# A change to a kernel

A Trainium2 kernel in raw Bass. Each change is traced through the code before it is run; then its result is given, and at the end why.

## The inputs

From the reference program:

~~~python
kernel_name = 'mk_conv_preact_d1_conv_nhwc384_839e98'
_drawn_inputs = setup_inputs
def setup_inputs(seed: int = 0):
    np.random.seed(seed)
    _w = jnp.asarray
    def _rec_inputs():
        import jax
        import jax.numpy as jnp
        _gk = jax.random.key(seed)
        x = -0.000357 + 1 * jax.random.normal(jax.random.fold_in(_gk, 1), (16, 56, 56, 384), jnp.float32)
        return x
    x = _rec_inputs()
    def _L0_conv_setup():
        import jax, jax.numpy as jnp
        import numpy as np
        WS = 7
        HEADS = 12
        HEAD_DIM = 32
        EMBED = 384
        SHIFTED = True
        DISP = WS // 2
        N = WS * WS
        NEG = float('-inf')
        def _shift_masks():
            ul = np.zeros((N, N), np.float32)
            ul[-DISP * WS:, :-DISP * WS] = NEG
            ul[:-DISP * WS, -DISP * WS:] = NEG
            lr = np.zeros((WS, WS, WS, WS), np.float32)
            lr[:, -DISP:, :, :-DISP] = NEG
            lr[:, :-DISP, :, -DISP:] = NEG
            lr = lr.reshape(N, N)
            return (ul, lr)
        def _rel_indices():
            idx = np.array([[x, y] for x in range(WS) for y in range(WS)])
            rel = idx[None, :, :] - idx[:, None, :] + WS - 1
            return rel
        key = jax.random.key(seed)
        k1, k2, k3, k4, k5 = jax.random.split(key, 5)
        B, H, W = (16, 56, 56)
        x = jax.random.normal(k1, (B, H, W, EMBED), jnp.float32)
        w_qkv = jax.random.normal(k2, (3 * HEADS * HEAD_DIM, EMBED), jnp.float32) * 0.02
        pos_emb = jax.random.normal(k3, (2 * WS - 1, 2 * WS - 1), jnp.float32)
        w_out = jax.random.normal(k4, (EMBED, HEADS * HEAD_DIM), jnp.float32) * 0.02
        b_out = jax.random.normal(k5, (EMBED,), jnp.float32) * 0.02
        return {'x': x, 'w_qkv': w_qkv, 'pos_emb': pos_emb, 'w_out': w_out, 'b_out': b_out}
    _L0_conv_all = _L0_conv_setup()
    _L0_conv_in = {k: v for k, v in _L0_conv_all.items() if k in ('w_qkv', 'pos_emb', 'w_out', 'b_out', )}
    del _L0_conv_all
    return {
        "x": x,
        "L0_conv_w_qkv": _L0_conv_in["w_qkv"],
        "L0_conv_pos_emb": _L0_conv_in["pos_emb"],
        "L0_conv_w_out": _L0_conv_in["w_out"],
        "L0_conv_b_out": _L0_conv_in["b_out"],
    }
def setup_inputs(seed=0):
    import zlib
    import numpy as np
    out = dict(_drawn_inputs(seed))
    spreads = {}
    factors = {'L0_conv_b_out': 2.851}
    for name, (base, spread) in spreads.items():
        noise = np.random.default_rng([zlib.crc32(name.encode()), seed]).standard_normal(out[name].shape)
        drawn = base * np.exp(spread * noise) if base else spread * noise
        out[name] = jnp.asarray(drawn.astype(out[name].dtype))
    for name, factor in factors.items():
        out[name] = (out[name] * factor).astype(out[name].dtype)
    return out
~~~

## The kernel

This version passes the check below. Parts that the changes do not touch are left out, as marked.

~~~python
from contextlib import ExitStack
from dataclasses import dataclass
import numpy as np
import concourse.bass as bass
from concourse import mybir
B, H, W, C = 16, 56, 56, 384
WS, HEADS, HD = 7, 12, 32
DISP = WS // 2
N = WS * WS
NW = W // WS
ROWS = B * (H // WS)
PAIRS = NW // 2
PT = 2 * N
RT = NW * N
HH = HEADS // 2
PAD = 64
KC = C // 128
GROUPS = 32
GC = C // GROUPS
EPS = 1e-5
TALL = WS - DISP
BIG = 1e30
SP_, SLABS, ST = 112, 4, 7
# ... lines 24 to 31 stand in the diff
    CONST_AT[_name] = (_at, _at + _n)
    _at += _n
CONST_COLS = _at
BIAS_ROWS, MASK_ROWS, MAX_ROWS = (0, 64), (49, 50, 51, 125, 126), (52, 113)
def place(kind, r, wc):
# ... lines 37 to 39 left out
def constants():
    t = {n: np.zeros((128, k), np.float32) for n, k in CONSTS}
    t["ident"][:] = np.eye(128)
    pin = t["perm_in"].reshape(128, 2, PT)
    pout = t["perm_out"].reshape(128, 2, 128)
    for kind in range(2):
        for r in range(WS):
            for wc in range(2 * WS):
                w, c = divmod(wc, WS)
                pin[place(kind, r, wc), kind, w * N + r * WS + c] = 1
                pout[w * PAD + r * WS + c, kind, place(kind, r, wc)] = 1
        pads = [w * PAD + i for w in range(2) for i in range(N, PAD)]
        for n, p in enumerate(pads):
            pout[p, kind, PT + n] = 1
# ... lines 54 to 60 stand in the diff
        t["picks"][tok, at + N - 1 - tok] = 1
    for row, pattern in zip(MASK_ROWS, (np.ones(N), right, ~right, low, ~low)):
        t["patterns"][:N, row] = BIG * pattern
    t["own_head"][:] = 1
    for at in MAX_ROWS:
# ... lines 66 to 72 stand in the diff
            kind = 2 * bottom + edge
            rows[m[0], kind, :, N:] = -1
            for at in MAX_ROWS:
                for w in range(2):
                    rows[at + w * HH:at + (w + 1) * HH, kind, w, :] = -1
# ... lines 78 to 88 stand in the diff
    t["ones"][:] = 1.0
    return np.concatenate([t[n] for n, _ in CONSTS], axis=1)
def need(eng, sem, value):
    if isinstance(value, int) and value <= 0:
        return
    eng.wait_ge(sem, value)
# ... lines 95 to 98 left out
ROW_UNITS = [u for parts in FILL for part in parts for u in part]
STAT_KINDS = ("mean", "var")
FZ_MEAN, FZ_SPREAD, FZ = 6, 8, 21
MEAN_STEPS, ROOT_STEPS = FZ_SPREAD - 2, FZ - FZ_SPREAD - 1
BS_MADE, SC_MADE = 13, 17
# ... lines 104 to 107 left out
class Tick:
    image: object
    part: int
    @property
    def n(self):
        return self.image * PARTS + self.part
    @property
    def known(self):
        return isinstance(self.image, int)
# ... lines 117 to 123 left out
    def measures(self):
        return not (self.known and self.image == B - 1)
    @property
    def finishes(self):
        return self.part == STAT_PART and self.measures
    @property
    def back(self):
        return Tick(self.image, self.part - 1) if self.part else Tick(self.image - 1, PARTS - 1)
    @property
    def ahead_image(self):
        return self.image + (self.part + 1) // PARTS
def step_units(tk, k):
    first, second, third = ([u for u in part if u[0] != "x" or not tk.last] for part in FILL[k % 4])
# ... lines 137 to 143 stand in the diff
def unit_at(tk, k, kind, i):
    return len(units_in(tk, range(k))) + units_in(tk, [k]).index((kind, i))
def x_before(tk, k):
    return [(k - 1, u, c) for u, c in units_in(tk, [k - 1]) if u == "x"] if k else []
assert not any(u == "x" for u, _ in units_in(Tick(0, 0), [7]))
X_TICK = [next(k for k in range(4) if ("x", c) in units_in(Tick(0, 0), [k])) for c in range(KC)]
ROW_FIRST = PRO_UNITS - 13
# ... lines 151 to 155 left out
def build(nc, x, w_qkv, pos, w_out, b_out, const, y):
    fp32, f16, bf16, i32 = mybir.dt.float32, mybir.dt.float16, mybir.dt.bfloat16, mybir.dt.int32
    ALU, ACT, AX = mybir.AluOpType, mybir.ActivationFunctionType, mybir.AxisListType
# ... lines 159 to 161 left out
    with ctx:
        def sb(name, shape, dt):
            return ctx.enter_context(nc.sbuf_tensor(name, shape, dt))
        def sem(name):
            return ctx.enter_context(nc.semaphore(name))
        cst = sb("cst", [128, CONST_COLS], fp32)
        def const_of(name, rows=128):
            a, b = CONST_AT[name]
            return cst[0:rows, a:b]
# ... lines 171 to 177 stand in the diff
        wh = sb("wh", [128, KC, 3 * C], f16)
        wl = sb("wl", [128, KC, 3 * C], f16)
        woh = sb("woh", [128, KC, C], f16)
        wol = sb("wol", [128, KC, C], f16)
        brow = sb("brow", [1, C], fp32)
        bout = sb("bout", [PT, C], fp32)
        amax = sb("amax", [128, 3], fp32)
        gmax = sb("gmax", [128, 3], fp32)
        p2 = sb("p2", [128, 3], fp32)
# ... lines 187 to 189 left out
        bs = sb("bs", [128, N], fp32)
        bd = sb("bd", [128, N], fp32)
        bhi = sb("bhi", [128, N], f16)
        blo = sb("blo", [128, N], f16)
        bt = sb("bt", [128, 4, 128], f16)
# ... lines 195 to 201 stand in the diff
        red2 = sb("red2", [SP_, GROUPS], fp32)
        red3 = sb("red3", [SP_, GROUPS], fp32)
        red4 = sb("red4", [SP_, GROUPS], fp32)
        dev = sb("dev", [SP_, SLABS, 2, GROUPS], fp32)
# ... lines 206 to 214 left out
        xs = sb("xs", [PT, 2, PAIRS, C], fp32)
        xb = sb("xb", [PT, 8, C], fp32)
        xn = sb("xn", [128, 2, NW, N], fp32)
        xh = sb("xh", [128, 2, KC, NW, PAD], f16)
        xl = sb("xl", [128, 2, KC, NW, PAD], f16)
        qk = sb("qk", [128, 4, KC, RT], f16)
# ... lines 221 to 227 stand in the diff
        pf = sb("pf", [128, HEADS, N], fp32)
        ph = sb("ph", [128, HEADS, 2 * PAD], f16)
        pl = sb("pl", [128, HEADS, 2 * PAD], f16)
        rv = sb("rv", [128, HEADS], fp32)
        av = sb("av", [128, HEADS, HD], fp32)
        ath = sb("ath", [128, KC, PT], f16)
        atl = sb("atl", [128, KC, PT], f16)
        ps_sa = ctx.enter_context(nc.psum_tensor("ps_sa", [128, 2, 512], fp32))
# ... lines 236 to 238 left out
        ps_pj = [ctx.enter_context(nc.psum_tensor(f"ps_pj{i}", [128, 512], fp32)) for i in range(2)]
        rows_out = ps_sa[:, :, HH * N:(HH + 1) * N]
# ... lines 241 to 246 left out
        s_pre = sem("scalars_made")
        s_gmax = sem("maxima_spread")
        s_bias = sem("bias_tables_made")
# ... lines 250 to 254 left out
        s_stack = [sem("stacks_filled_even"), sem("stacks_filled_odd")]
        s_store = [sem(f"pair_stored_{i}") for i in range(8)]
        s_pj = sem("unit_in_psum")
        s_pjr = sem("unit_taken")
        s_hi = sem("high_part_written")
        s_xh = sem("x_high_written")
# ... lines 261 to 267 stand in the diff
        s_mw = sem("maxima_by_window")
        s_tp = sem("shift_rows_in_psum")
        s_tc = sem("shift_rows_taken")
        s_rb = sem("shift_rows_spread")
# ... lines 272 to 283 left out
        STACK = 12 * 16
        LOADS = (2 * 3 + 4) * 16
# ... lines 286 to 288 left out
        def hi_index(tk, k, kind, i):
            before = 10 + 20 * tk.n + 10 * (k // 4)
            return before + [u for u in ROW_UNITS if u[0] != "x"].index((kind, i))
        def x_units(tk, k, c):
            return 6 + 6 * tk.n + 3 * (k // 4) + c
# ... lines 294 to 297 left out
        def move_row(eng, dram_, tile_of, sems, pair, load, at):
            na, nb = TALL, DISP
            image, row_a, row_b = at
# ... lines 301 to 319 left out
        def rows_of(tk, odd):
# ... lines 321 to 325 left out
        def bias_kind(tk, odd, pair):
            edge = 1 if pair == PAIRS - 1 else 0
            return (2 if odd and tk.part == PARTS - 1 else 0) + edge
        block = ctx.enter_context(nc.Block())
        @block.sync
        def _(sp):
# ... lines 332 to 340 left out
            row = 2 * WS - 1
# ... lines 342 to 346 left out
            def load_row(tk, odd):
                at = rows_of(tk, odd)
# ... lines 349 to 363 left out
            def stack_row(b, done_units, free):
                reach(s_pjr, done_units)
                reach(s_st, free)
                for part, (kp, qp) in enumerate(((K_HIGH, Q_HIGH), (K_HIGH, Q_LOW), (K_LOW, Q_HIGH))):
                    to = slice(32 * part, 32 * part + 32)
                    for g in range(4):
                        sp.dma_start(stack[to, b, g, :, :, :],
                                     qk[32 * g:32 * g + 32, kp:qp + 1:qp - kp, :, :]).then_inc(s_stack[b], 16)
# ... lines 372 to 390 left out
            def store(t, tk, j):
# ... lines 392 to 394 left out
                at = rows_of(tk, j // 4)
                move_row(sp, y, xb[:, j, :], s_store[j], j % 4, False, at)
            def image(m):
                for part in range(PARTS):
                    step(Tick(m, part))
            for m in range(B):
                image(m)
# ... lines 402 to 406 left out
        def _(pool):
# ... lines 408 to 414 left out
            for w in range(2):
                nc.gpsimd.memset(ph[:, :, w * PAD + N:(w + 1) * PAD], 1.0).then_inc(s_init, 1)
            pool.wait_ge(s_pre, 3)
            nc.gpsimd.partition_all_reduce(gmax[:, :], amax[:, :], 128, RMAX).then_inc(s_gmax, 1)
            def x_low(unit, index, slot, b, c, used):
                pool.wait_ge(s_pjr, unit)
                pool.wait_ge(s_xh, index + 1)
                need(pool, s_pj, used)
                nc.gpsimd.tensor_tensor(xl[:, b, c, :, 0:N], xn[:, slot, :, :], xh[:, b, c, :, 0:N],
                                        ALU.subtract).then_inc(s_xl, 1)
            def residual(t, n, j):
                if j >= 8:
                    n, j = n + 1, j - 8
                pool.wait_ge(s_load[j // 4], LOADS * (n + 1))
                need(pool, s_store[j], STORES[j % 4] * n)
                nc.gpsimd.tensor_tensor(xb[:, j, :], xs[:, j // 4, j % 4, :], bout[:, :], ALU.add).then_inc(s_xb, 1)
            for c in range(KC):
# ... lines 432 to 438 stand in the diff
                pool.wait_ge(s_rb, t + 1)
                pool.wait_ge(s_xb, min(t + 5, 8 * (LAST + 1)) if isinstance(t, int) else t + 5)
                pool.wait_ge(s_xl, x_lows)
                pool.wait_ge(s_ph, t + 1)
                need(pool, s_pv, t)
                nc.gpsimd.tensor_tensor(pl[PAD:, :, PAD:PAD + N], pf[PAD:, :, :], ph[PAD:, :, PAD:PAD + N],
                                        ALU.subtract).then_inc(s_pl[1], 1)
            def x_lows(tk, k):
                for at, kind, c in x_before(tk, k):
                    odd = at // 4
                    x_low(unit_count(tk, at, kind, c), x_units(tk, at, c), (odd + c) % 2, odd, c, x_free(tk, odd))
            def step(tk):
                n = tk.n
                for k in range(8):
# ... lines 453 to 461 left out
                    nc.gpsimd.tensor_tensor(
                        rb[:, :, :, :], tq[:, :, :].unsqueeze(2).broadcast_to([128, 2, HH, N]),
                        const_of("own_head").unsqueeze(1).unsqueeze(3).broadcast_to([128, 2, HH, N]),
                        ALU.mult).then_inc(s_rb, 1)
            def image(m):
                for part in range(PARTS):
                    step(Tick(m, part))
            for m in range(B):
                image(m)
            split_probabilities(8 * (LAST + 1) - 1, 6 * LAST + 6)
        @block.scalar
        def _(act):
            def high(unit, kind, i, b, p_free, stack_sem, stack_need, bank):
                act.wait_ge(s_pj, unit)
                if kind == "v":
                    need(act, s_pv, p_free)
                    nc.scalar.activation(vh[:, b, i, :, 0:HD], ps_pj[bank][:, 0:C].rearrange("p (h d) -> p h d", h=HEADS),
                                         ACT.Copy).then_inc(s_hi, 1)
                else:
                    need(act, stack_sem, stack_need)
                    nc.scalar.activation(qk[:, K_HIGH if kind == "k" else Q_HIGH, i, :], ps_pj[bank][:, 0:RT],
                                         ACT.Copy).then_inc(s_hi, 1)
            def x_high(unit, slot, b, c, used):
                act.wait_ge(s_pjr, unit)
                need(act, s_pj, used)
# ... lines 487 to 497 left out
            def units(tk, k, part):
                base, n = units_before(tk), tk.n
                odd = k // 4
                for kind, i in step_units(tk, k)[part]:
                    j = unit_at(tk, k, kind, i)
                    if kind not in STAT_KINDS and kind != "x":
                        high(base + j + 1, kind, i, 1 - odd, 8 * n + 4 * odd - 4 + i + 1,
                             s_stack[odd], STACK * (n + 1), j % 2)
            def x_highs(tk, k):
                for at, kind, c in x_before(tk, k):
                    odd = at // 4
                    x_high(unit_count(tk, at, kind, c), (odd + c) % 2, odd, c, x_free(tk, odd))
            def step(tk):
                for k in range(8):
                    t = 8 * tk.n + k
# ... lines 513 to 523 left out
            def attended_high(t):
                act.wait_ge(s_at, t + 1)
                need(act, s_out, t)
                nc.scalar.activation(ath[:, :, :], at_out[:, :, 0:PT], ACT.Copy).then_inc(s_ah, 1)
            def shift_rows(t):
                act.wait_ge(s_tp, t + 1)
                need(act, s_rb, t)
                nc.scalar.activation(tq[:, :, :], rows_out, ACT.Copy).then_inc(s_tc, 1)
            def probabilities(t):
                act.wait_ge(s_st, t + 1)
                for w in range(2):
                    need(act, s_pl[w], t)
                nc.scalar.activation(pf[:, :, :].rearrange("p (a h) n -> p a (h n)", a=2), ps_st[:, :, 0:HH * N], ACT.Exp,
                                     scale=sc[:, 0:1])
                need(act, s_pv, t)
                for w in range(2):
                    rows = slice(w * PAD, (w + 1) * PAD)
# ... lines 541 to 544 left out
            act.wait_ge(s_pre, SC_MADE)
            def image(m):
# ... lines 547 to 556 left out
        def _(dve):
            made = [0]
            def pre(ins):
                made[0] += 1
                ins.then_inc(s_pre, 1)
                dve.wait_ge(s_pre, made[0])
# ... lines 563 to 567 left out
            nc.vector.memset(ps_sa[:, :, :], 0.0).then_inc(s_zero, 1)
# ... lines 569 to 571 left out
            nc.vector.tensor_reduce(amax[:, 0:1], wnat[:, :, :], AX.XY, ALU.max, apply_absolute_value=True).then_inc(s_pre, 1)
            nc.vector.tensor_reduce(amax[:, 1:2], wonat[:, :, :], AX.XY, ALU.max, apply_absolute_value=True).then_inc(s_pre, 1)
            nc.vector.tensor_reduce(amax[:, 2:3], bn[:, :], AX.X, ALU.max, apply_absolute_value=True).then_inc(s_pre, 1)
# ... lines 575 to 577 left out
            pre(nc.vector.tensor_scalar(p2[:, 0:2].bitcast(i32), gmax[:, 0:2].bitcast(i32), 0x7F800000, None, ALU.bitwise_and))
            pre(nc.vector.reciprocal(sg[:, 0:2], p2[:, 0:2]))
            pre(nc.vector.scalar_tensor_tensor(sc[:, 0:1], p2[:, 0:1], HD ** -0.5, p2[:, 0:1], ALU.mult, ALU.mult))
            pre(nc.vector.scalar_tensor_tensor(sc[:, 1:2], sg[:, 0:1], HD ** 0.5, sg[:, 0:1], ALU.mult, ALU.mult))
            pre(nc.vector.tensor_tensor(sc[:, 2:3], p2[:, 0:1], p2[:, 1:2], ALU.mult))
            pre(nc.vector.tensor_scalar(gmax[:, 2:3], gmax[:, 2:3], sc[:, 1:2], 2.0 ** -60, ALU.mult, ALU.max))
            pre(nc.vector.tensor_scalar(p2[:, 2:3].bitcast(i32), gmax[:, 2:3].bitcast(i32), 0x7F800000, None, ALU.bitwise_and))
            pre(nc.vector.reciprocal(sg[:, 2:3], p2[:, 2:3]))
            pre(nc.vector.tensor_scalar(bs[:, :], bn[:, :], sc[:, 1:2], None, ALU.mult))
            assert made[0] == BS_MADE
            pre(nc.vector.tensor_scalar(bd[:, :], bs[:, :], sg[:, 2:3], None, ALU.mult))
            pre(nc.vector.tensor_copy(bhi[:, :], bd[:, :]))
            pre(nc.vector.tensor_tensor(blo[:, :], bd[:, :], bhi[:, :], ALU.subtract))
            pre(nc.vector.tensor_copy(bt[:, :, :].rearrange("p a b -> p (a b)"), const_of("mask_rows")))
            for w in range(2):
                cols = slice(w * PAD, w * PAD + N)
                for part, at in ((bhi, 0), (blo, 64)):
                    nc.vector.tensor_copy(bt[at:at + N, :, cols],
                                          part[at:at + N, :].unsqueeze(1).broadcast_to([N, 4, N])).then_inc(s_bias, 1)
            for hh in range(2):
# ... lines 598 to 604 stand in the diff
                for c in range(KC):
                    for a in range(3 if kind == "w" else 1):
                        hi_, lo_ = (wh, wl) if kind == "w" else (woh, wol)
                        s = sg[:, 0:1] if kind == "w" else sg[:, 1:2]
                        cols = slice(a * C, (a + 1) * C)
                        dve.wait_ge(s_pj, u + 1)
                        nc.vector.tensor_scalar(hi_[:, c, cols], ps_pj[u % 2][:, 0:C], s, None, ALU.mult).then_inc(s_cast, 1)
                        dve.wait_ge(s_cast, u + 1)
# ... lines 613 to 622 stand in the diff
            def stat_sums():
                nc.vector.tensor_reduce(red1[:, :], st6[:, :, :, 1:5:3].rearrange("p s g e -> p g s e"), AX.XY,
                                        ALU.add).then_inc(s_fz, 1)
                nc.vector.tensor_reduce(red2[:, :], st6[:, :, :, 2:6:3].rearrange("p s g e -> p g s e"), AX.XY,
                                        ALU.add).then_inc(s_fz, 1)
            def stat_mean(unit, bank):
                dve.wait_ge(s_pj, unit)
                nc.vector.tensor_copy(meanb[:, :], ps_pj[bank][:, 0:GROUPS]).then_inc(s_pjr, 1)
            def stat_after_mean(slot, base, i):
                dve.wait_ge(s_fz, base + 2 + i)
                if i == 0:
                    ins = nc.vector.tensor_tensor(dev[:, :, :, :], st6[:, :, :, 1:5:3].rearrange("p s g e -> p s e g"),
                                                  meanb[0:SP_, :].unsqueeze(1).unsqueeze(1).broadcast_to(
                                                      [SP_, SLABS, 2, GROUPS]), ALU.subtract)
                elif i == 1:
                    ins = nc.vector.tensor_tensor(dev2[:, :, :, :], dev[:, :, :, :], dev[:, :, :, :], ALU.mult)
                elif i == 2:
                    ins = nc.vector.tensor_reduce(red3[:, :], dev2[:, :, :, :].rearrange("p s e g -> p g (s e)"), AX.X,
                                                  ALU.add)
                elif i == 3:
                    ins = nc.vector.scalar_tensor_tensor(red4[:, :], red2[:, :], 2.0 / (ST * GC), red3[:, :], ALU.mult,
                                                         ALU.add)
                elif i == 4:
                    ins = nc.vector.tensor_tensor(spread[:, :, :], group, meanb[:, :].unsqueeze(1).broadcast_to(
                        [128, KC, GROUPS]), ALU.mult)
                else:
                    ins = nc.vector.tensor_reduce(coef[:, slot, 0:KC], spread[:, :, :], AX.X, ALU.add)
                ins.then_inc(s_fz, 1)
            def stat_var(unit, bank):
                dve.wait_ge(s_pj, unit)
                nc.vector.tensor_scalar(varb[:, :], ps_pj[bank][:, 0:GROUPS], EPS, None, ALU.add).then_inc(s_pjr, 1)
                dve.wait_ge(s_pjr, unit)
                nc.vector.tensor_scalar(rs1[:, :].bitcast(i32), varb[:, :].bitcast(i32), 1, None,
                                        ALU.logical_shift_right).then_inc(s_fz, 1)
            def stat_root(slot, base, i):
                v, y = varb[:, :], rs0[:, :]
                dve.wait_ge(s_fz, base + FZ_SPREAD + 1 + i)
# ... lines 660 to 680 left out
            dve.wait_ge(s_pjr, u + 1)
# ... lines 682 to 689 left out
            dve.wait_ge(s_fz, FZ)
            def x_norm(unit, bank, index, slot, img, c):
                dve.wait_ge(s_pj, unit)
                need(dve, s_xh, index - 1)
                need(dve, s_xl, index - 1)
                nc.vector.tensor_scalar(xn[:, slot, :, :].rearrange("p w n -> p (w n)"), ps_pj[bank][:, 0:RT],
                                        coef[:, img, c:c + 1], coef[:, img, KC + c:KC + c + 1],
                                        ALU.subtract, ALU.mult).then_inc(s_pjr, 1)
            def low(bank, hi, kind, i, b, p_free, stack_sem, stack_need):
                dve.wait_ge(s_hi, hi)
                if kind == "v":
                    need(dve, s_pv, p_free)
                    nc.vector.tensor_tensor(vl[:, b, i, :, :], ps_pj[bank][:, 0:C].rearrange("p (h d) -> p h d", h=HEADS),
                                            vh[:, b, i, :, 0:HD], ALU.subtract).then_inc(s_pjr, 1)
                else:
                    need(dve, stack_sem, stack_need)
                    hp, lp = (K_HIGH, K_LOW) if kind == "k" else (Q_HIGH, Q_LOW)
                    nc.vector.tensor_tensor(qk[:, lp, i, :], ps_pj[bank][:, 0:RT], qk[:, hp, i, :],
                                            ALU.subtract).then_inc(s_pjr, 1)
            for c in range(KC):
                x_norm(u + 1, u % 2, c, c % 2, 0, c)
                u += 1
            h = 0
            for kind, i in ROW_UNITS:
                if kind == "x":
                    x_norm(u + 1, u % 2, KC + i, (KC + i) % 2, 0, i)
                else:
                    low(u % 2, h + 1, kind, i, 0, 0, None, 0)
                    h += 1
                u += 1
            assert u == PRO_UNITS
            def units(tk, k, part):
                base, odd, n = units_before(tk), k // 4, tk.n
                for kind, i in step_units(tk, k)[part]:
                    j = unit_at(tk, k, kind, i)
                    if kind == "x":
                        if i == 0:
                            dve.wait_ge(s_fz, FZ * (tk.ahead_image + 1))
                        x_norm(base + j + 1, j % 2, x_units(tk, k, i), (odd + i) % 2, tk.ahead_image, i)
                    elif kind == "mean":
                        stat_mean(base + j + 1, j % 2)
                    elif kind == "var":
                        stat_var(base + j + 1, j % 2)
# ... lines 733 to 751 stand in the diff
                nc.vector.tensor_tensor(
                    mw[:, :, :, :], mx[:, k % 2, :].rearrange("p (a h) -> p a h", a=2).unsqueeze(2).broadcast_to([128, 2, 2, HH]),
                    const_of("window").unsqueeze(1).unsqueeze(3).broadcast_to([128, 2, 2, HH]), ALU.mult).then_inc(s_mw, 1)
            def max_columns(part):
                at = MAX_ROWS[part]
                return mt[:, :, at:at + 2 * HH].rearrange("p a (w h) -> p a w h", w=2)
            def maxima_high(t):
                dve.wait_ge(s_mw, t + 1)
                need(dve, s_tp, t)
# ... lines 761 to 767 left out
            def normalize(t):
                dve.wait_ge(s_rv, t + 1)
                need(dve, s_at, t)
                nc.vector.tensor_tensor(av[:, :, :], pv_out[:, :, 0:HD], rv[:, :].unsqueeze(2).broadcast_to([128, HEADS, HD]),
                                        ALU.mult).then_inc(s_av, 1)
            def output(t, j):
                dve.wait_ge(s_out, t + 1)
                dve.wait_ge(s_xb, t + 1)
                nc.vector.scalar_tensor_tensor(xb[:, j % 8, :], ps_post[0:PT, 0:C], sc[0:PT, 2:3], xb[:, j % 8, :],
                                               ALU.mult, ALU.add).then_inc(s_fin, 1)
            def split_probabilities(t):
                dve.wait_ge(s_ph, t + 1)
                need(dve, s_pv, t)
                nc.vector.tensor_tensor(pl[0:PAD, :, 0:N], pf[0:PAD, :, :], ph[0:PAD, :, 0:N],
                                        ALU.subtract).then_inc(s_pl[0], 1)
            def step(tk):
                measured, n = 0, tk.n
                steps = iter([(stat_after_mean, i) for i in range(MEAN_STEPS)] + [(stat_root, i) for i in range(ROOT_STEPS)])
                def between(since=4):
                    if not tk.finishes or k < since:
                        return
                    f, i = next(steps, (None, 0))
                    if f:
                        if f is stat_after_mean and i == 0:
                            dve.wait_ge(s_pjr, unit_count(tk, 4, "mean", 0))
# ... lines 793 to 799 stand in the diff
                    if not (tk.first and k < 3):
                        attended_low(t - 3)
                    if tk.finishes and k == 4:
                        dve.wait_ge(s_bn, SLABS + 2 + n)
# ... lines 804 to 817 left out
                    if tk.measures and BN_AT[k]:
                        measure((tk.part + 1) % PARTS, range(measured, measured + BN_AT[k]), measured + BN_AT[k] == GROUPS)
# ... lines 820 to 830 left out
            def image(m):
                for part in range(PARTS):
                    step(Tick(m, part))
            for m in range(B):
                image(m)
# ... lines 836 to 848 left out
        def _(pe):
            mm = nc.tensor.matmul
            def bank_free(unit):
                need(pe, s_pjr, unit - 2)
            pe.wait_ge(s_const, 16 * (4 + 2 * WS))
            u = 0
            for kind in ("w", "o"):
                for c in range(KC):
                    for a in range(3 if kind == "w" else 1):
                        bank_free(u + 1)
                        for i in range(3):
                            src = wnat[:, 3 * a + i, :] if kind == "w" else wonat[:, i, :]
                            m = nc.tensor.transpose(ps_pj[u % 2][:, i * 128:(i + 1) * 128], src[:, c * 128:(c + 1) * 128], ident)
# ... lines 862 to 871 stand in the diff
                bank_free(unit)
                pe.wait_ge(s_fz, fz)
                mm(ps_pj[bank][:, 0:GROUPS], const_of("mean_of", SP_), (red1 if kind == "mean" else red4)[:, :],
                   start=True, stop=True).then_inc(s_pj, 1)
            stat_unit("mean", u + 1, u % 2, 2)
            stat_unit("var", u + 2, (u + 1) % 2, FZ_MEAN)
            u += 2
            def x_unit(unit, bank, b, c, loaded):
                bank_free(unit)
                pe.wait_ge(s_load[b], loaded)
                for p in range(PAIRS):
                    m = nc.tensor.transpose(ps_pj[bank][:, p * PT:(p + 1) * PT], xs[:, b, p, c * 128:(c + 1) * 128],
                                            perm_in[:, 1 if p == PAIRS - 1 else 0, :])
                m.then_inc(s_pj, 1)
            def project_unit(unit, bank, kind, i, b, x_ready):
                bank_free(unit)
                pe.wait_ge(s_xh, x_ready)
                pe.wait_ge(s_xl, x_ready)
                for c in range(KC):
                    for n_, (xa, wa) in enumerate(((xh, wh), (xh, wl), (xl, wh))):
                        on = dict(start=c == 0 and n_ == 0, stop=c == KC - 1 and n_ == 2)
                        if kind == "v":
                            m = mm(ps_pj[bank][:, 0:C], xa[:, b, c, 2 * i:2 * i + 2, :].rearrange("p w n -> p (w n)"),
                                   wa[:, c, 2 * C:3 * C], **on)
                        else:
                            o = (C if kind == "k" else 0) + i * 128
                            m = mm(ps_pj[bank][:, 0:RT].rearrange("p (w n) -> p w n", w=NW), wa[:, c, o:o + 128],
                                   xa[:, b, c, :, 0:N], **on)
                m.then_inc(s_pj, 1)
            for c in range(KC):
                x_unit(u + 1, u % 2, 0, c, LOADS)
                u += 1
            for kind, i in ROW_UNITS:
                if kind == "x":
                    x_unit(u + 1, u % 2, 1, i, LOADS)
                else:
                    project_unit(u + 1, u % 2, kind, i, 0, KC)
                u += 1
            def units(tk, k, part):
                base, odd, n = units_before(tk), k // 4, tk.n
                for kind, i in step_units(tk, k)[part]:
                    j = unit_at(tk, k, kind, i)
                    if kind == "x":
                        x_unit(base + j + 1, j % 2, odd, i, LOADS * (n + 2))
                    elif kind in STAT_KINDS:
                        stat_unit(kind, base + j + 1, j % 2, FZ * (tk.image + 1) + (2 if kind == "mean" else FZ_MEAN))
                    else:
                        project_unit(base + j + 1, j % 2, kind, i, 1 - odd, 6 * n + 6 + 3 * odd)
            def score_blocks(out, b, p, hh, transposed, **flags):
                for hi in range(HH):
                    c, g = divmod(hh * HH + hi, 4)
                    for w in range(2):
                        cols = slice((2 * p + w) * N, (2 * p + w + 1) * N)
                        k_, q_ = stack[0:96, b, g, 0, c, cols], stack[0:96, b, g, 1, c, cols]
                        a, r = (k_, q_) if transposed else (q_, k_)
                        m = mm(out[w * PAD:w * PAD + N, hh, hi * N:(hi + 1) * N], a, r, **flags)
                return m
            def scores(t, tk, k):
# ... lines 930 to 939 stand in the diff
                need(pe, s_tc, t)
                for hh in range(2):
                    m = mm(rows_out[:, hh, :], mt[:, hh, :], eb[:, :], start=True, stop=True)
                m.then_inc(s_tp, 1)
            def transposed_scores(t, tk, k):
                odd, p = k // 4, k % 4
                pe.wait_ge(s_rb, t + 1)
                need(pe, s_ph, t)
                kind = bias_kind(tk, odd, p)
                for hh in range(2):
                    out = ps_st[:, hh, 0:HH * N]
                    mm(out, bt[:, kind, :], rb[:, hh, :, :].rearrange("p h n -> p (h n)"),
                       start=True, stop=False, skip_group_check=True)
                    m = score_blocks(ps_st, odd, p, hh, True, start=False, stop=True, skip_group_check=True)
                m.then_inc(s_st, 1)
            def attend(t, tk, k):
# ... lines 956 to 958 left out
                pe.wait_ge(s_pjr, v_unit(tk, odd, p) + 1)
                need(pe, s_av, t)
                for h in range(HEADS):
                    out, v = pv_out[:, h, :], vh[:, odd, p, h, :]
                    mm(out, ph[:, h, :], v, start=True, stop=False, skip_group_check=True)
                    mm(out[:, 0:HD], ph[:, h, :], vl[:, odd, p, h, :], start=False, stop=False, skip_group_check=True)
                    m = mm(out, pl[:, h, :], v, start=False, stop=True, skip_group_check=True)
                m.then_inc(s_pv, 1)
            def transpose_attended(t, k):
                pe.wait_ge(s_av, t + 1)
                need(pe, s_fin, t)
# ... lines 970 to 974 left out
            def project_out(t):
                pe.wait_ge(s_al, t + 1)
                for c in range(KC):
                    for n_, (a, w) in enumerate(((ath, woh), (ath, wol), (atl, woh))):
                        m = mm(ps_post[0:PT, 0:C], a[:, c, :], w[:, c, :], start=c == 0 and n_ == 0,
# ... lines 980 to 1000 left out
                    if not (tk.last and k >= 4):
                        units(tk, k, 2)
            def image(m):
                for part in range(PARTS):
# ... lines 1005 to 1011 stand in the diff
            transpose_attended(end - 3, 5)
            attend(end - 2, Tick(B - 1, PARTS - 1), 6)
            transposed_scores(end - 1, Tick(B - 1, PARTS - 1), 7)
            project_out(end - 3)
# ... lines 1016 to 1020 left out
def kernel(x, L0_conv_w_qkv, L0_conv_pos_emb, L0_conv_w_out, L0_conv_b_out):
# ... lines 1022 to 1025 left out
    arrays = {f"in_{k}": np.ascontiguousarray(v) for k, v in arrays.items()}
# ... lines 1027 to 1032 left out
~~~

## The check

Each version is built for the chip and then run in the instruction-level simulator with its race detector on. The run must end, and the outputs must be finite and agree with the reference within bounds. A version can fail by a data race, a semaphore race, a deadlock, NaN or inf, wrong values, a read of memory that it has not written, or a refusal by the build. The simulator fills memory that was never written with NaN and refuses most reads of bytes that still belong to an earlier tile.

## Change 1, to the kernel above

~~~diff
--- before.py
+++ after.py
@@ -24,8 +24,8 @@
 HALVES = 2 * SLABS
 IMG_ROWS = H // WS
 LAST = ROWS // 2 - 1
-CONSTS = [("ident", 128), ("perm_in", 2 * PT), ("perm_out", 256), ("flip", 128), ("mask_rows", 512),
-          ("picks", 128), ("patterns", 128), ("mask", 4 * N), ("eye", N), ("window", 2), ("own_head", HH),
+CONSTS = [("ident", 128), ("perm_in", 2 * PT), ("perm_out", 256), ("mask_rows", 512),
+          ("picks", 128), ("patterns", 128), ("rows_of", 512), ("row_masks", 512), ("row_kinds", N), ("eye", N), ("window", 2), ("own_head", HH),
           ("group", KC * GROUPS), ("mean_of", 128), ("ones", 128)]
 CONST_AT, _at = {}, 0
 for _name, _n in CONSTS:
@@ -54,7 +54,6 @@
     tok = np.arange(N)
     low, right = tok // WS >= TALL, tok % WS >= TALL
     for w in range(2):
-        t["flip"][N - 1 - tok, w * PAD + tok] = 1
         t["eye"][w * PAD + tok, tok] = 1
         t["window"][w * PAD:(w + 1) * PAD, w] = 1
     for at in BIAS_ROWS:
@@ -66,7 +65,12 @@
         for w in range(2):
             t["own_head"][at + w * HH:at + (w + 1) * HH] = np.eye(HH)
     rows = t["mask_rows"].reshape(128, 4, 2, PAD)
-    mask = t["mask"].reshape(2, PAD, 4, N)
+    rows_of = t["rows_of"].reshape(128, 4, 2, PAD)
+    row_masks = t["row_masks"].reshape(128, 4, 2, PAD)
+    for at in BIAS_ROWS:
+        rows_of[at + N - 1 - tok, :, :, tok] = 1
+    for row, pattern in zip(MASK_ROWS, (np.ones(N), right, ~right, low, ~low)):
+        t["row_kinds"][row] = pattern
     m = MASK_ROWS
     for bottom in range(2):
         for edge in range(2):
@@ -78,11 +82,13 @@
             if edge:
                 rows[m[1], kind, 1, :N] = -1.0 * ~right
                 rows[m[2], kind, 1, :N] = -1.0 * right
-                mask[1, :N, kind] -= BIG * (right[:, None] != right[None, :])
+                row_masks[m[1], kind, 1, :N] = -BIG * ~right
+                row_masks[m[2], kind, 1, :N] = -BIG * right
             if bottom:
                 rows[m[3], kind, :, :N] = -1.0 * ~low
                 rows[m[4], kind, :, :N] = -1.0 * low
-                mask[:, :N, kind] -= BIG * (low[:, None] != low[None, :])
+                row_masks[m[3], kind, :, :N] = -BIG * ~low
+                row_masks[m[4], kind, :, :N] = -BIG * low
     ch = np.arange(C).reshape(KC, 128).T
     t["group"][:] = (ch[:, :, None] // GC == np.arange(GROUPS)).reshape(128, -1)
     t["mean_of"][:] = 1.0 / (SP_ * HALVES)
@@ -137,7 +143,7 @@
     return first, second, [("mean", 0)] * (k == 4 and tk.finishes) + [("var", 0)] * (k == 5 and tk.finishes) + third
 def units_in(tk, ks=range(8)):
     return [u for k in ks for part in step_units(tk, k) for u in part]
-PRO_UNITS = 12 + 2 + 2 + 3 + 13
+PRO_UNITS = 12 + 1 + 2 + 3 + 13
 IMAGE_UNITS = sum(len(units_in(Tick(0, part))) for part in range(PARTS))
 def units_before(tk):
     return PRO_UNITS + tk.image * IMAGE_UNITS + sum(len(units_in(Tick(tk.image, part))) for part in range(tk.part))
@@ -171,7 +177,6 @@
         ident = const_of("ident")
         perm_in = const_of("perm_in", PT).rearrange("p (k n) -> p k n", k=2)
         perm_out = const_of("perm_out").rearrange("p (k n) -> p k n", k=2)
-        mask_c = const_of("mask").rearrange("p (k n) -> p k n", k=4)
         group = const_of("group").rearrange("p (c g) -> p c g", c=KC)
         wnat = sb("wnat", [128, 9, C], fp32)
         wonat = sb("wonat", [128, 3, C], fp32)
@@ -195,7 +200,8 @@
         rb = sb("rb", [128, 2, HH, N], bf16)
         eb = sb("eb", [128, N], bf16)
         tq = sb("tq", [128, 2, N], bf16)
-        bc = sb("bc", [128, 4, N], fp32)
+        bsel = sb("bsel", [128, 4, 128], bf16)
+        bmov = sb("bmov", [128, N], f16)
         sx = sb("sx", [SP_, 2, ST, C], fp32)
         st6 = sb("st6", [SP_, SLABS, GROUPS, 6], fp32)
         red1 = sb("red1", [SP_, GROUPS], fp32)
@@ -221,7 +227,6 @@
         stack = sb("stack", [96, 2, 4, 2, KC, RT], f16)
         vh = sb("vh", [128, 2, PAIRS, HEADS, HD + 1], f16)
         vl = sb("vl", [128, 2, PAIRS, HEADS, HD], f16)
-        lg = sb("lg", [128, 2, HH, N], fp32)
         mx = sb("mx", [128, 2, HEADS], fp32)
         mw = sb("mw", [128, 2, 2, HH], fp32)
         mt = sb("mt", [128, 2, 128], bf16)
@@ -261,7 +266,6 @@
         s_xl = sem("x_low_written")
         s_xb = sem("residual_made")
         s_sa = sem("scores_in_psum")
-        s_lg = sem("logits_made")
         s_mx = sem("maxima_made")
         s_mh = sem("maxima_high")
         s_ml = sem("maxima_low")
@@ -432,7 +436,7 @@
                 x_low(ROW_FIRST - KC + c + 1, c, c % 2, 0, c, 0)
             for c in range(KC):
                 x_low(ROW_FIRST + ROW_UNITS.index(("x", c)) + 1, KC + c, (KC + c) % 2, 1, c, 0)
-            pool.wait_ge(s_pjr, 14)
+            pool.wait_ge(s_pjr, 13)
             for j in range(3):
                 residual(j, 0, j)
             def split_probabilities(t, x_lows):
@@ -598,7 +602,13 @@
                 nc.vector.scalar_tensor_tensor(mt[:, hh, :], const_of("picks"), p2[:, 2:3], const_of("patterns"),
                                                ALU.mult, ALU.add).then_inc(s_bias, 1)
             nc.vector.tensor_copy(eb[:, :], const_of("eye")).then_inc(s_bias, 1)
-            dve.wait_ge(s_bias, 7)
+            nc.vector.tensor_copy(bmov[:, :], const_of("row_kinds")).then_inc(s_bias, 1)
+            nc.vector.scalar_tensor_tensor(bsel[:, :, :].rearrange("p a b -> p (a b)"), const_of("rows_of"), p2[:, 2:3],
+                                           const_of("row_masks"), ALU.mult, ALU.add).then_inc(s_bias, 1)
+            dve.wait_ge(s_bias, 9)
+            for part, at in ((bhi, 0), (blo, 64)):
+                nc.vector.tensor_copy(bmov[at:at + N, :], part[at:at + N, :]).then_inc(s_bias, 1)
+            dve.wait_ge(s_bias, 11)
             assert made[0] == SC_MADE
             u = 0
             for kind in ("w", "o"):
@@ -613,10 +623,6 @@
                         nc.vector.scalar_tensor_tensor(lo_[:, c, cols], ps_pj[u % 2][:, 0:C], s, hi_[:, c, cols],
                                                        ALU.mult, ALU.subtract).then_inc(s_pjr, 1)
                         u += 1
-            dve.wait_ge(s_pj, u + 1)
-            nc.vector.tensor_tensor(bc[:, :, :], mask_c, ps_pj[u % 2][:, 0:N].unsqueeze(1).broadcast_to([128, 4, N]),
-                                    ALU.add).then_inc(s_pjr, 1)
-            u += 1
             dve.wait_ge(s_pj, u + 1)
             nc.vector.tensor_copy(bout[:, :], ps_pj[u % 2][0:PT, 0:C]).then_inc(s_pjr, 1)
             u += 1
@@ -733,19 +739,14 @@
                     else:
                         low(j % 2, hi_index(tk, k, kind, i) + 1, kind, i, 1 - odd,
                             8 * n + 4 * odd - 4 + i + 1, s_stack[odd], STACK * (n + 1))
-            def logits(t, tk, k):
-                dve.wait_ge(s_sa, t + 1)
-                bias = bc[:, bias_kind(tk, k // 4, k % 4), :]
-                nc.vector.tensor_tensor(lg[:, :, :, :], ps_sa[:, :, 0:HH * N].rearrange("p a (h n) -> p a h n", h=HH),
-                                        bias.unsqueeze(1).unsqueeze(1).broadcast_to([128, 2, HH, N]),
-                                        ALU.add).then_inc(s_lg, 1)
             def attended_low(t):
                 dve.wait_ge(s_ah, t + 1)
                 need(dve, s_out, t)
                 nc.vector.tensor_tensor(atl[:, :, :], at_out[:, :, 0:PT], ath[:, :, :], ALU.subtract).then_inc(s_al, 1)
             def maxima(t, k):
-                dve.wait_ge(s_lg, t + 1)
-                nc.vector.tensor_reduce(mx[:, k % 2, :], lg[:, :, :, :].rearrange("p a h n -> p (a h) n"), AX.X,
+                dve.wait_ge(s_sa, t + 1)
+                nc.vector.tensor_reduce(mx[:, k % 2, :].rearrange("p (a h) -> p a h", a=2),
+                                        ps_sa[:, :, 0:HH * N].rearrange("p a (h n) -> p a h n", h=HH), AX.X,
                                         ALU.max).then_inc(s_mx, 1)
             def maxima_by_window(t, k):
                 dve.wait_ge(s_mx, t + 1)
@@ -793,7 +794,6 @@
                         f(tk.image + 1, FZ * (tk.image + 1), i)
                 for k in range(8):
                     t = 8 * n + k
-                    logits(t, tk, k)
                     maxima(t, k)
                     if not (tk.last and k >= 4):
                         units(tk, k, 0)
@@ -862,10 +862,6 @@
                         m.then_inc(s_pj, 1)
                         u += 1
             bank_free(u + 1)
-            pe.wait_ge(s_pre, BS_MADE)
-            mm(ps_pj[u % 2][:, 0:N], const_of("flip", N), bs[0:N, :], start=True, stop=True).then_inc(s_pj, 1)
-            u += 1
-            bank_free(u + 1)
             mm(ps_pj[u % 2][0:PT, 0:C], const_of("ones", 1)[:, 0:PT], brow[:, :], start=True, stop=True).then_inc(s_pj, 1)
             u += 1
             def stat_unit(kind, unit, bank, fz):
@@ -930,10 +926,16 @@
                 odd, p, n = k // 4, k % 4, tk.n
                 if p == 0:
                     pe.wait_ge(s_stack[odd], STACK * (n + 1))
-                need(pe, s_lg, t)
+                need(pe, s_mx, t)
                 need(pe, s_tc, t)
+                kind = bias_kind(tk, odd, p)
                 for hh in range(2):
-                    m = score_blocks(ps_sa, odd, p, hh, False, start=True, stop=True)
+                    for w in range(2):
+                        rows = slice(w * PAD, (w + 1) * PAD)
+                        mm(ps_sa[rows, hh, 0:HH * N].rearrange("p (h n) -> p h n", h=HH), bsel[:, kind, rows],
+                           bmov[:, :].unsqueeze(1).broadcast_to([128, HH, N]), start=True, stop=False, skip_group_check=True)
+                for hh in range(2):
+                    m = score_blocks(ps_sa, odd, p, hh, False, start=False, stop=True, skip_group_check=True)
                 m.then_inc(s_sa, 1)
             def shift_rows(t):
                 pe.wait_ge(s_ml, t + 1)
@@ -1005,7 +1007,7 @@
                     step(Tick(m, part))
             pe.wait_ge(s_init, 8)
             pe.wait_ge(s_zero, 1)
-            pe.wait_ge(s_bias, 7)
+            pe.wait_ge(s_bias, 11)
             for m in range(B):
                 image(m)
             end = 8 * (LAST + 1)
~~~

### Trace

1. Hunks in order.
   - `CONSTS`: drops `flip` and `mask`; adds `rows_of` (512), `row_masks` (512), `row_kinds` (49).
   - `constants()`: fills the new tables; drops the `flip` and `mask` fills.
   - `PRO_UNITS`: 12+2+2+3+13 = 32 becomes 12+1+2+3+13 = 31.
   - SBUF: drops `mask_c`, `bc`, `lg`; adds `bsel` bf16 [128,4,128] and `bmov` f16 [128,49]. Semaphore `s_lg` goes.
   - Pool: `s_pjr` wait 14 becomes 13.
   - Vector prologue: four more `s_bias` increments; the `bc` unit goes.
   - Vector loop: `logits` goes; `maxima` reads `ps_sa` directly after `s_sa`.
   - Tensor: the flip unit goes with its `s_pre` wait; `scores` waits on `s_mx`, puts bias matmuls first and then accumulates; final `s_bias` wait 11.

2. Tables. `row_kinds[50] = right` and `row_masks[50] = -BIG * ~right` give -1e30 where the query is not right and the key is. Row 51 gives the opposite pair. Together they are the old `right[:, None] != right[None, :]`. Rows 125 and 126 do the same for `low`. `rows_of[at + N - 1 - tok, ..., tok] = 1` reproduces the old flip: output token 0 takes row 48, or row 112 for the low part. Pad columns 49..63 are zero, so pad rows of the scores get 0, as before. The reshapes are views of contiguous arrays, so the fills reach `t`.

3. New operands. `bmov` is first written whole from `row_kinds`. After `dve.wait_ge(s_bias, 9)`, rows 0..48 take `bhi` and rows 64..112 take `blo`; mask rows 49, 50, 51, 125 and 126 survive. Increments: 4 (`bt`) + 2 (`mt`) + 1 (`eb`) + 2 = 9, then 11, all from one engine. Tensor waits for 11 before the first image. `bsel` holds powers of two and -1e30 in bf16, so nothing overflows. The operand mix f16 with bf16 already appears in the `bt` by `rb` product. The values come to p2·(bhi+blo), which is `bs`.

4. Does the accumulation in `ps_sa` hold? For each `hh`, the two bias matmuls write rows 0..63 and 64..127, columns 0..293, with `start=True`. The Trainium skill's PSUM page says that such a matmul clears the bits of the bank over the quadrants it writes, and that a later unflagged one adds where the bit is set. The two w halves are different quadrants, so neither clears the other. The score blocks for `hh` 0 and 1 add afterwards, and `rows_out` (columns 294..342) is written in a later call. Nothing is lost.

5. Reuse of `ps_sa`. At t=0 nothing is awaited but the stack. At t=1, `need(pe, s_mx, 1)` covers the reduction that reads both banks and `need(pe, s_tc, 1)` covers Scalar's copy. At t=1023 the values are 1023. `shift_rows(t)` waits for `s_ml`, which is downstream of `s_mx`. The reduction's input [128,2,6,49] and output [128,2,6] agree. Closed.

6. Removed waits. `pe.wait_ge(s_pre, BS_MADE)` protected the read of `bs`, which is gone. The next matmul reads `brow`; Tensor already waited for `s_const` at 16·18 before the first transpose. Pool's wait of 13 is 12 weight units plus `bout`, which is correct. Space: constants +749 columns (2996 B), `bsel`+`bmov` 1122 B, minus `bc` 784 B and `lg` 2352 B: about 1 KB more, small.

7. Unit numbering in the prologue. u = 0..11 weights, 12 `bout`, 13 and 14 statistics, 15..17 x units, 18..30 the thirteen `ROW_UNITS`. `assert u == PRO_UNITS` holds at 31. The bank is `u % 2`, so the last prologue unit (number 31, u=30) sits in `ps_pj[0]`.

8. Does the loop carry on with the other bank? In `units`, `base = units_before(tk)` is 31 for the first tick, but the bank is `j % 2` with j from 0: `project_unit(base + j + 1, j % 2, ...)`. Unit 32 therefore uses `ps_pj[0]` again. Before the change, unit 32 (u=31) was in bank 1 and unit 33 in bank 0, so the banks alternated.

9. What does unit 32 wait for? `bank_free(32)` is `need(pe, s_pjr, 30)`: units up to 30 taken. That promises nothing about unit 31, still held in the same bank until its `s_pjr` reaches 31. Unit 32's first matmul overwrites bank 0 while Scalar's `high` and Vector's `low` for unit 31 read it. For unit 33, bank 1 was last used by unit 30 and the wait is 31, which is enough. Later ticks have 26 or 28 units, both even, so only this junction breaks.

10. Could another wait order it? `project_unit` also waits for `s_xh` and `s_xl` at 6, which concern the x units alone. `scores(0)` waits for `s_stack[0]`, whose DMAs follow `reach(s_pjr, done_units)`; that argument and the contents of `FILL` are left out. A stack carries only k and q, while v goes straight to `vh` and `vl`. The assertion excludes an x from the last slot, and v is needed latest, so a v unit in last place is the natural layout; the stack wait then need not cover it. `scores(0)` itself has no wait on Vector (`s_mx` need 0). Whether `shift_rows` precedes the first units is also unseen, but the printed Vector order puts `units(tk, k, 0)` directly after `maxima`.

11. Weighing. Bias tables, accumulation, counts and the `s_mx` handover hold. The odd `PRO_UNITS` breaks the alternation on which `bank_free(unit - 2)` rests, leaving a write to `ps_pj[0]` unordered with the reads of unit 31. The forecast is a data race on that bank at the start of the main loop; the remaining doubt is a hidden wait that covers all 31 units.

Verdict before the run: it fails with a data race (chance of passing: 14 in 100).

### Result

The version failed with a data race.

~~~text
PsumBankConflict: PSUM bank conflict (core 0): PE WRITE(ps_pj0) and the earlier DVE READ(ps_pj0) both use PSUM bank 6, partitions 0-31, and nothing orders them: the earlier instruction is DVE instruction #253 and engine PE is only synchronized with DVE instructions through #252.
Prior Instruction I-26056 : DVE TensorTensor wait:S[high_part_written]>=10 out=[dt.float16@vl_set+1152:[[3072, 128], [1, 384]]] in=[dt.float32@ps_pj0_set:[[512, 128], [1, 384]], dt.float16@vh_set+1188:[[3168, 128], [33, 12], [1, 32]]] op=AluOpType.subtract  update:S[unit_taken]++1
Current Instruction I-46191 :  PE Matmult wait:S[x_low_written]>=6 out=[dt.float32@ps_pj0_set:[[512, 128], [1, 392]]] in=[dt.float16@xh_set+1536:[[3072, 128], [64, 8], [1, 49]], dt.float16@wh_set:[[3456, 128], [1, 128]]] start_tensor_calc=True stop_tensor_calc=False tile_size=(128, 128) tile_position=(0, 0) 
~~~

## Trying a fix

Steps 8 and 9 found it: the message's DVE #253 is unit 31's `low` on `ps_pj0` (v, `i` 3), the Matmult is unit 32. Step 9's `need(pe, s_pjr, 30)` reaches only #252; Tensor needs one wait for `PRO_UNITS`, as only this junction repeats a bank.

~~~diff
--- before.py
+++ after.py
@@ -1009,4 +1009,5 @@
             pe.wait_ge(s_zero, 1)
             pe.wait_ge(s_bias, 11)
+            pe.wait_ge(s_pjr, PRO_UNITS)
             for m in range(B):
                 image(m)
~~~

Vector's last prologue `low` follows Scalar's `high` through `s_hi`, so `s_pjr` at 31 orders both reads of `ps_pj[0]` before unit 32. Unit 32 is written after the wait, so its increment cannot race the count, and the prologue of Vector needs nothing from Tensor's main loop, so a deadlock is unlikely. Later banks alternate because the tick counts are even. The remaining risk is a fault in the new score accumulation that the early stop hid. Chance of passing: 86 in 100.

The patched version passed the check.

The run confirms that waiting for all 31 prologue units orders the two accesses; the patched version was not run on a chip. The patch cures the fault but orders more than the fault needs: the wait stands before `image(0)`, so all of Tensor's loop work comes after it, not unit 32 alone. Carrying the prologue's parity into the loop's bank index, on Tensor, Scalar and Vector alike, would be another cure. That Vector's prologue needs nothing from Tensor's loop rested partly on left-out lines.

## Why change 1 failed

By the code, a wait for `unit - 2` guards a bank only while consecutive units alternate banks. Before the change an even `PRO_UNITS` ended the prologue in bank 1, and the loop's restart at j=0 fitted. A chip is exposed too: the Trainium skill's PSUM page says that a TensorE write meeting a VectorE access in one bank and quadrant raises `PSUM_COLLISION`. Chip behaviour of this version: not run.

The trace in hindsight. The forecast was right, and by the real cause: steps 8 and 9 found the repeated bank and the wait of 30.

Step 5 is false in "At t=1023 the values are 1023": `ROWS` is 16·8 = 128, `LAST` is 63, so t ends at 511; the ordering it argues still holds. Step 9 is false in "Later ticks have 26 or 28 units": `step_units` drops x units when `tk.last`, so `units_in` counts 26 − 6 = 20 for such a tick, and since the printed loops skip `units` when `tk.last and k >= 4`, only 10 of them are issued; all these numbers are even. Step 3's "which is `bs`" holds only up to the f16 rounding of `blo`.

Step 10 leaned on the left-out `FILL` and on the likelihood that a v unit comes last. The message settles that: `vl_set+1152` is v with i=3, and no hidden wait covered it. The pass of the patched version agrees with the clean findings on tables, accumulation and the `s_mx` handover in the simulator.

To carry over. When a change alters the number of units that take two buffers in turn, check each place where the buffer index restarts: either the next unit still takes the other buffer, or a wait reaches the last use of the buffer it takes, because a wait for `unit - 2` alone protects a buffer only while consecutive units alternate.
